# A change to a kernel

A Trainium2 kernel in Tile for eight cores. Each change is traced through the code before it is run; then its result is given, and at the end why.

## The inputs

From the reference program:

~~~python
kernel_name = 'mk_adj_preln_d4_adj_r2_61312c'
~~~

The reference program's inputs, by name, type and shape, before any split over the cores:

~~~text
x: bfloat16 [8, 1024, 256]
adj: bfloat16 [8, 1024, 1024]
nodemask: bfloat16 [8, 1024]
L0_gnn_Wqk: bfloat16 [256, 512]
L0_gnn_Wv: bfloat16 [256, 256]
L1_gnn_Wq: bfloat16 [256, 256]
L1_gnn_bq: bfloat16 [256]
L1_gnn_Wk: bfloat16 [256, 256]
L1_gnn_bk: bfloat16 [256]
L1_gnn_Wv: bfloat16 [256, 256]
L1_gnn_bv: bfloat16 [256]
L1_gnn_Wo: bfloat16 [256, 256]
L1_gnn_bo: bfloat16 [256]
L2_gnn_W1: bfloat16 [512, 256]
L2_gnn_b1: bfloat16 [512]
L2_gnn_gamma: bfloat16 [512]
L2_gnn_beta: bfloat16 [512]
L2_gnn_W2: bfloat16 [256, 512]
L2_gnn_b2: bfloat16 [256]
L3_gnn_Wq_w: bfloat16 [256, 256]
L3_gnn_Wq_b: bfloat16 [256]
L3_gnn_Wk_w: bfloat16 [256, 256]
L3_gnn_Wk_b: bfloat16 [256]
L3_gnn_Wv_w: bfloat16 [256, 256]
L3_gnn_Wv_b: bfloat16 [256]
~~~

## The kernel

This version passes the check below.

~~~python
from concourse import bass, mybir
from concourse.masks import make_identity
from concourse.replica_groups import get_cc_xor_peer_info
BF = mybir.dt.bfloat16
F32 = mybir.dt.float32
ALU = mybir.AluOpType
ACT = mybir.ActivationFunctionType
AX = mybir.AxisListType
ET = mybir.EngineType
N = 1024
D = 256
P = 128
T = N // P
H = 8
HD = D // H
L1_SCALE = 2.0 * HD ** -0.5
NEG = -3.0e38
EPS = 1e-5
LAG = 8
def input_shard_spec():
    b = ("core_a", "core_b", "hbm")
    return {"x": (b, None, None), "adj": (b, None, None), "nodemask": (b, None)}
def kernel(tc, ins, outs):
    nc = tc.nc
    with (
        tc.sbuf_pool(name="const", bufs=1) as cp,
        tc.sbuf_pool(name="work", bufs=3) as wp,
        tc.sbuf_pool(name="att", bufs=4) as ap_,
        tc.psum_pool(name="psS", bufs=2) as psS,
        tc.psum_pool(name="psB", bufs=4) as psB,
        tc.manual_schedule(engines={ET.PE, ET.Activation, ET.DVE, ET.Pool, ET.SP}),
    ):
        build(tc, nc, ins, outs[0], cp, wp, ap_, psS, psB)
PIECES = tuple((t, 1) for t in range(T))
def build(tc, nc, ins, out, cp, wp, ap_, psS, psB):
    x_in, adj_in, mask_in = ins["x"], ins["adj"], ins["nodemask"]
    V, S, G_, PE, SP = nc.vector, nc.scalar, nc.gpsimd, nc.tensor, nc.sync
    def ps_small(shape, dtype=F32):
        return psB.tile(shape, dtype, name="b")
    S.preload_act_table_set("natural_log_exp_and_others")
    xb = cp.tile([P, T, D], BF, name="xb", tag="t_xb_qT")
    xpm = cp.tile([P, T, D], BF, name="xpm", tag="t_xpm_h2")
    adjT = cp.tile([P, T, N], BF, name="adjT")
    adj = cp.tile([P, T, N], BF, name="adj", tag="t_adj_ev")
    wqkT = cp.tile([P, 4, D], BF, name="wqkT", tag="t_wqk_W1")
    w0 = cp.tile([P, 2, 2 * D], BF, name="w0", tag="t_w0_W2")
    adj_rows = adj_in[0].rearrange("(p t) k -> t p k", t=T)
    xb_src = x_in[0].rearrange("(t p) d -> p t d", p=P)
    SP.dma_start(out=xb[:, 0:4, :], in_=xb_src[:, 0:4, :])
    S.dma_start(out=xb[:, 4:8, :], in_=xb_src[:, 4:8, :])
    mrow = cp.tile([T, P], BF, name="mrow")
    S.dma_start(out=mrow[:], in_=mask_in[0].rearrange("(r p) -> r p", p=P))
    S.dma_start(out=w0[:], in_=ins["L0_gnn_Wqk"][:, :].rearrange("(a p) o -> p a o", p=P))
    for t in range(T):
        SP.dma_start_transpose(out=adjT[:, :, t * P:(t + 1) * P], in_=adj_rows[t])
    SP.dma_start(out=xpm[:], in_=x_in[0].rearrange("(p t) d -> p t d", t=T))
    def wT(name, rows, cols, tag=None):
        t = cp.tile([P, cols // P, rows], BF, name=name + "T", tag=tag or name + "T")
        SP.dma_start_transpose(out=t[:], in_=ins[name][:, :])
        return t
    WkT = wT("L1_gnn_Wk", D, D)
    WqT = wT("L1_gnn_Wq", D, D)
    adj_pm = adj_in[0].rearrange("(p t) k -> p t k", t=T)
    SP.dma_start(out=adj[:, 0:2, :], in_=adj_pm[:, 0:2, :])
    WvT = wT("L1_gnn_Wv", D, D)
    SP.dma_start(out=adj[:, 2:8, :], in_=adj_pm[:, 2:8, :])
    WoT = wT("L1_gnn_Wo", D, D)
    V3T = wT("L3_gnn_Wv_w", D, D)
    epsc = cp.tile([P, 1], F32, name="epsc")
    G_.memset(epsc[:], EPS)
    neghalf = cp.tile([P, 1], F32, name="neghalf")
    G_.memset(neghalf[:], -0.5)
    ident = cp.tile([P, P], BF, name="ident")
    make_identity(nc, ident[:])
    mpm = cp.tile([P, T], BF, name="mpm")
    G_.dma_start(out=mpm[:], in_=mask_in[0].rearrange("(p t) -> p t", t=T))
    vec = cp.tile([22, P], BF, name="vec")
    r = 0
    for v, n in [
        (ins["L1_gnn_bq"], 2), (ins["L1_gnn_bk"], 2), (ins["L1_gnn_bv"], 2),
        (ins["L2_gnn_b1"], 4), (ins["L2_gnn_gamma"], 4), (ins["L2_gnn_beta"], 4),
        (ins["L3_gnn_Wq_b"], 2), (ins["L3_gnn_Wk_b"], 2),
    ]:
        src = v[0, :] if len(v.shape) == 2 else v[:]
        G_.dma_start(out=vec[r:r + n, :], in_=src.rearrange("(r p) -> r p", p=P))
        r += n
    mpmf = cp.tile([P, T], F32, name="mpmf")
    G_.tensor_copy(mpmf[:], mpm[:])
    identf = cp.tile([P, P], F32, name="identf")
    make_identity(nc, identf[:])
    ones_mat = cp.tile([P, P], F32, name="ones_mat")
    G_.memset(ones_mat[:], 1.0)
    mean_mat = cp.tile([P, P], BF, name="mean_mat")
    G_.memset(mean_mat[:], 1.0 / 512)
    hmask = cp.tile([P, 4], F32, name="hmask")
    G_.memset(hmask[:], 0.0)
    for j in range(4):
        G_.memset(hmask[32 * j:32 * j + 32, j:j + 1], 1.0)
    def bc_load(name):
        t = cp.tile([P, D], BF, name=name + "_bc")
        G_.dma_start(out=t[:], in_=ins[name][:].partition_broadcast(P))
        return t
    Wq3 = cp.tile([P, 2, D], BF, name="Wq3")
    Wk3 = cp.tile([P, 2, D], BF, name="Wk3")
    NQ = 4
    qTz = cp.tile([P, 4, 2, NQ * P], BF, name="qTz")
    def rstd(dst, var, scale=1.0):
        S.activation(dst, var, ACT.Ln, bias=epsc[:], scale=scale)
        S.activation(dst, dst, ACT.Exp, scale=-0.5)
    def tr_pair(xn, hT, t, slots, eng="s"):
        ps = ps_small([P, 2, 2 * P], BF)
        for k in range(2):
            for a in range(2):
                PE.transpose(ps[:, a, k * P:(k + 1) * P], xn[:, t + k, a * P:(a + 1) * P], ident[:])
        if not slots:
            if eng == "v":
                V.tensor_scalar_max(hT[:, :, t * P:(t + 2) * P], ps[:], 0.0)
            else:
                S.activation(hT[:, :, t * P:(t + 2) * P], ps[:], ACT.Relu)
            return
        for a in range(2):
            o = hT[:, a, :].rearrange("p (q t) -> p t q", t=T)[:, t:t + 2, :]
            i = ps[:, a, :].rearrange("p (t q) -> p t q", t=2)
            if eng == "v":
                V.tensor_copy(o, i)
            else:
                S.copy(o, i)
    def tr_slot(xn, hT, t, n, eng):
        ps = ps_small([P, 2, n * P], BF)
        for k in range(n):
            for a in range(2):
                PE.transpose(ps[:, a, k * P:(k + 1) * P], xn[:, t + k, a * P:(a + 1) * P], ident[:])
        (V.tensor_copy if eng == "v" else S.copy)(hT[:, :, t * P:(t + n) * P], ps[:])
    def tr_pair_split(xn, hT, t):
        for a in range(2):
            ps = ps_small([P, 2, P], BF)
            for k in range(2):
                PE.transpose(ps[:, k, :], xn[:, t + k, a * P:(a + 1) * P], ident[:])
            o = hT[:, a, :].rearrange("p (q t) -> p t q", t=T)[:, t:t + 2, :]
            (V.tensor_copy if a else S.copy)(o, ps[:])
    def warm(n):
        ps = psS.tile([P, N], F32, name="s")
        for _ in range(n):
            PE.matmul(ps[:, 0:512], ident[:], xb[:, 0:2, :], start=True, stop=True)
    def stats_all(ts, src, mv):
        prev = None
        for t in ts:
            st = wp.tile([P, 6], F32, name="bnst", bufs=6)
            V.bn_stats(st[:], src(t))
            if prev is not None:
                V.bn_aggr(mv[:, prev[0], :], prev[1][:])
            prev = (t, st)
        V.bn_aggr(mv[:, prev[0], :], prev[1][:])
    def neg_mean(eng, nm, mv, rs, ts):
        if eng is V:
            V.scalar_tensor_tensor(nm[:, ts], mv[:, ts, 0], -1.0, rs[:, ts], ALU.mult, ALU.mult)
            return
        for t in range(ts.start, ts.stop):
            eng.tensor_scalar(nm[:, t:t + 1], mv[:, t, 0:1], rs[:, t:t + 1], -1.0, ALU.mult, ALU.mult)
    def relu_ln(dst, src, rs, nm, t):
        S.activation(dst, src, ACT.Relu, bias=nm[:, t:t + 1], scale=rs[:, t:t + 1])
    mv0 = cp.tile([P, T, 2], F32, name="mv0")
    rs0 = cp.tile([P, T], F32, name="rs0")
    xn0 = cp.tile([P, T, D], BF, name="xn0", tag="t_xn")
    hm = cp.tile([P, T, D], BF, name="hm", tag="t_hm_z2")
    h0T = cp.tile([P, 2, N], BF, name="h0T", tag="t_hT")
    nm0 = cp.tile([P, T], F32, name="nm0")
    maskT = cp.tile([P, T], F32, name="maskT")
    def hm0(eng, t):
        eng.tensor_scalar(hm[:, t, :], xn0[:, t, :], 0.0, maskT[:, t:t + 1], ALU.max, ALU.mult)
    def agg_mm(ps, t, js, first, last):
        for j in js:
            PE.matmul(
                ps, adjT[:, j, t * P:(t + 1) * P], hm[:, j, :], start=first and j == js[0], stop=last and j == js[-1]
            )
    def xn_v(t):
        V.tensor_scalar(
            xn0[:, t, :], xb[:, t, :], mv0[:, t, 0:1], rs0[:, t:t + 1], ALU.subtract, ALU.mult
        )
    xbt = lambda t: xb[:, t, :]
    stats_all(range(0, 4), xbt, mv0)
    rstd(rs0[:, 0:4], mv0[:, 0:4, 1])
    mps = ps_small([P, T], BF)
    PE.transpose(mps[:], mrow[:], ident[0:T, 0:T])
    wps = [ps_small([P, 2, D], BF) for _ in range(2)]
    for b in range(4):
        for a in range(2):
            PE.transpose(wps[b // 2][:, b % 2, a * P:(a + 1) * P], w0[:, a, b * P:(b + 1) * P], ident[:])
    stats_all(range(4, 6), xbt, mv0)
    neg_mean(V, nm0, mv0, rs0, slice(0, 4))
    V.tensor_copy(maskT[:], mps[:])
    stats_all(range(6, 8), xbt, mv0)
    for b in range(2):
        V.tensor_copy(wqkT[:, 2 * b:2 * b + 2, :], wps[b][:])
    relu_ln(xn0[:, 0, :], xb[:, 0, :], rs0, nm0, 0)
    relu_ln(xn0[:, 1, :], xb[:, 1, :], rs0, nm0, 1)
    rstd(rs0[:, 4:8], mv0[:, 4:8, 1])
    relu_ln(xn0[:, 2, :], xb[:, 2, :], rs0, nm0, 2)
    relu_ln(xn0[:, 3, :], xb[:, 3, :], rs0, nm0, 3)
    hm0(V, 0)
    hm0(V, 1)
    xn_v(4)
    xn_v(5)
    hm0(V, 4)
    hm0(V, 5)
    xn_v(6)
    hm0(V, 2)
    xn_v(7)
    hm0(V, 6)
    hm0(V, 7)
    hm0(V, 3)
    G_.memset(qTz[:], 0.0)
    G_.dma_start(out=w0[:, :, D:2 * D], in_=ins["L0_gnn_Wv"][:, :].rearrange("(a p) o -> p a o", p=P))
    bo_bc, b2_bc, bv3_bc = bc_load("L1_gnn_bo"), bc_load("L2_gnn_b2"), bc_load("L3_gnn_Wv_b")
    for w, n in ((Wq3, "L3_gnn_Wq_w"), (Wk3, "L3_gnn_Wk_w")):
        G_.dma_start(out=w[:], in_=ins[n][:, :].rearrange("(a p) d -> p a d", p=P))
    HT = cp.tile([P, T, N], BF, name="HT", tag="t_HT_wt3")
    HB = cp.tile([P, T, N], BF, name="HB", tag="t_HB_rr")
    x = cp.tile([P, T, D], F32, name="x")
    wl = cp.tile([P, T], F32, name="wl")
    be = cp.tile([P, T], F32, name="be")
    h0T_s = h0T[:].rearrange("p a (q t) -> p a t q", t=T)
    qts = {}
    warm(3)
    agg0 = psS.tile([P, N], F32, name="s")[:, 0:D]
    tr_pair(xn0, h0T, 0, False)
    agg_mm(agg0, 0, (0, 1), True, False)
    tr_pair(xn0, h0T, 2, False)
    agg_mm(agg0, 0, (4, 5), False, False)
    for a in range(2):
        ps = ps_small([P, D])
        for tb in range(2):
            PE.matmul(
                ps[:], wqkT[:, tb, a * P:(a + 1) * P], wqkT[:, 2 + tb, :], start=tb == 0, stop=tb == 1
            )
        S.copy(w0[:, a, 0:D], ps[:])
    tr_pair(xn0, h0T, 4, False)
    agg_mm(agg0, 0, (2, 6, 7, 3), False, True)
    tr_pair(xn0, h0T, 6, False, "v")
    def q_mm(t):
        ps = ps_small([P, D])
        for a in range(2):
            PE.matmul(ps[:], h0T_s[:, a, t, :], w0[:, a, 0:D], start=a == 0, stop=a == 1)
        qts[t] = wp.tile([P, D], F32, name="qt", tag="qt", bufs=3)
        S.activation(qts[t][:], ps[:], ACT.Copy, scale=mpmf[:, t:t + 1])
    v0 = {}
    def hb(eng, *es):
        for e in es:
            if eng is S:
                S.activation(HB[:, e, :], HT[:, e, :], ACT.Copy, scale=be[:, e:e + 1])
            else:
                eng.tensor_scalar(HB[:, e, :], HT[:, e, :], be[:, e:e + 1], 1.0, ALU.mult, ALU.mult)
    def v_mm(*ts):
        for t in ts:
            if t % 4 == 0:
                v0[t // 4] = psS.tile([P, 4, D], F32, name="s")
            for a in range(2):
                PE.matmul(v0[t // 4][:, t % 4, :], h0T_s[:, a, t, :], w0[:, a, D:2 * D], start=a == 0, stop=a == 1)
    def ht(*es):
        for e in es:
            V.tensor_scalar(
                HT[:, e, :], adjT[:, e, :], 0.0, 0.0, ALU.not_equal, ALU.add, accum_out=be[:, e:e + 1]
            )
    def be_inv(e):
        V.tensor_scalar_max(be[:, e:e + 4], be[:, e:e + 4], 1.0)
        V.reciprocal(be[:, e:e + 4], be[:, e:e + 4])
    agg1 = ps_small([P, D])[:]
    agg_mm(agg1, 1, tuple(range(T)), True, True)
    for t in range(3):
        q_mm(t)
    for t in range(T):
        ps = agg0
        if t == 1:
            ps = agg1
        elif t:
            ps = ps_small([P, D])[:] if t % 2 else psS.tile([P, N], F32, name="s")[:, 0:D]
            agg_mm(ps, t, tuple(range(T)), True, True)
        if t == 2:
            vps = ps_small([P, 22], BF)
            PE.transpose(vps[:], vec[:], ident[0:22, 0:22])
            vT = cp.tile([P, 22], F32, name="vT")
            S.copy(vT[:], vps[:])
        if 2 <= t < T - 1:
            q_mm(t + 1)
        if t == 4:
            hb(S, 2)
        junk = wp.tile([P, D], BF, name="junk", bufs=2)
        V.tensor_tensor_reduce(
            out=junk[:], in0=ps, in1=qts[t][:], scale=1.0 / 16, scalar=0.0,
            op0=ALU.mult, op1=ALU.add, accum_out=wl[:, t:t + 1],
        )
        if t == 1:
            ht(0, 1)
        if t == 2:
            ht(2, 3)
            be_inv(0)
            hb(G_, 0, 1, 3)
        if t in (3, 4):
            ht(2 * t - 2)
            ht(2 * t - 1)
    bqT, bkT, bvT = vT[:, 0:2], vT[:, 2:4], vT[:, 4:6]
    b1T, gamT, betT = vT[:, 6:10], vT[:, 10:14], vT[:, 14:18]
    b3qT = vT[:, 18:20]
    b3b = cp.tile([P, 2], BF, name="b3b")
    G_.tensor_copy(b3b[:], b3qT)
    wmx = cp.tile([P, 1], F32, name="wmx")
    V.reduce_max(wmx[:], wl[:], axis=AX.X)
    be_inv(4)
    hb(V, 7)
    hb(S, 6)
    hb(G_, 4, 5)
    v_mm(0, 1, 2, 3)
    psm = ps_small([P, P])
    PE.matmul(psm[:], wmx[:].to_broadcast([P, P]), identf[:], start=True, stop=True)
    v_mm(4, 5, 6, 7)
    ngm = cp.tile([P, 1], F32, name="ngm")
    V.tensor_reduce(ngm[:], psm[:], axis=AX.X, op=ALU.max, negate=True)
    we = cp.tile([P, T], F32, name="we")
    wes = cp.tile([P, 1], F32, name="wes")
    S.activation(we[:], wl[:], ACT.Exp, bias=ngm[:], scale=1.0, accum_out=wes[:])
    psz = ps_small([P, 1])
    PE.matmul(psz[:], ones_mat[:], wes[:], start=True, stop=True)
    sm = cp.tile([P, T], F32, name="sm")
    rz0 = cp.tile([P, 1], F32, name="rz0")
    V.reciprocal(rz0[:], psz[:])
    V.tensor_scalar_mul(sm[:], we[:], rz0[:])
    Gm = cp.tile([P, T, N], BF, name="Gm")
    left = [N - m * P for m in range(T)]
    def g_bank(*parts, ps=None):
        ps = ps_small([P, 512]) if ps is None else ps
        o = 0
        for n, (m, c0, w) in enumerate(parts):
            for e in range(T):
                PE.matmul(
                    ps[:, o:o + w], HT[:, e, m * P:(m + 1) * P], HB[:, e, c0:c0 + w], start=e == 0, stop=e == T - 1
                )
                if e < T - 1 or n < len(parts) - 1:
                    yield w / 2048
            o += w
        o = 0
        for m, c0, w in parts:
            S.copy(Gm[:, m, c0:c0 + w], ps[:, o:o + w])
            o += w
            left[m] -= w
            if left[m] == 0 and m < T - 1:
                SP.dma_start_transpose(out=Gm[:, m + 1:T, m * P:(m + 1) * P], in_=Gm[:, m, (m + 1) * P:N])
        yield w / 2048
    hn1 = cp.tile([P, T, D], BF, name="hn1", tag="t_xn")
    h1T = cp.tile([P, 2, N], BF, name="h1T", tag="t_hT")
    mv1 = cp.tile([P, T, 2], F32, name="mv1")
    rs1 = cp.tile([P, T], F32, name="rs1")
    nm1 = cp.tile([P, T], F32, name="nm1")
    kT = cp.tile([P, 2, N], BF, name="kT", tag="t_kT")
    qT = cp.tile([P, 2, N], BF, name="qT", tag="t_xb_qT")
    def nat(dst, m, half):
        return dst[:, m, :].rearrange("p (q t) -> p t q", t=T)[:, 4 * half:4 * half + 4, :]
    def proj(W, hT, m, half):
        ps = ps_small([P, 512])
        for a in range(2):
            PE.matmul(
                ps[:].rearrange("p (t q) -> p t q", t=4), W[:, a, m * P:(m + 1) * P], nat(hT, a, half),
                start=a == 0, stop=a == 1,
            )
        return ps
    def k_proj(W, bias, dst, hT, m, half, eng):
        ps = proj(W, hT, m, half)[:].rearrange("p (t q) -> p t q", t=4)
        if eng == "v":
            V.tensor_scalar_add(nat(dst, m, half), ps, bias[:, m:m + 1])
        else:
            S.activation(nat(dst, m, half), ps, ACT.Identity, bias=bias[:, m:m + 1])
    def q_proj(W, bias, dst, hT, m, half, eng):
        ps = proj(W, hT, m, half)
        o = dst[:, m, half * 512:(half + 1) * 512]
        if eng == "v":
            V.tensor_scalar_add(o, ps[:], bias[:, m:m + 1])
        else:
            S.activation(o, ps[:], ACT.Identity, bias=bias[:, m:m + 1])
    def q_strips(j, t, n):
        js = slice(32 * j, 32 * j + 32)
        b = (t % NQ) * P
        G_.dma_start(out=qTz[js, j, :, b:b + n * P], in_=qT[js, :, t * P:(t + n) * P])
    def q_mask(h):
        G_.tensor_scalar(
            qTz[:, h % 4, h // 4, 0:P], qT[:, h // 4, 0:P], hmask[:, h % 4:h % 4 + 1], 1.0, ALU.mult, ALU.mult
        )
    sts = {}
    def s_mm(u):
        t, h = u // H, u % H
        sts[u] = psS.tile([P, N], F32, name="s")
        for half in range(2):
            hs = slice(half * 512, (half + 1) * 512)
            PE.matmul(sts[u][:, hs], qTz[:, h % 4, h // 4, (t % NQ) * P:(t % NQ + 1) * P], kT[:, h // 4, hs], start=True, stop=True)
    bst = {}
    def ln1_add(*ts):
        for k in ts:
            V.scalar_tensor_tensor(
                x[:, k, :], v0[k // 4][:, k % 4, :], sm[:, k:k + 1], xpm[:, k, :], ALU.mult, ALU.add
            )
    def ln1_add_pool(k):
        S.activation(x[:, k, :], v0[k // 4][:, k % 4, :], ACT.Copy, scale=sm[:, k:k + 1])
        G_.tensor_add(x[:, k, :], x[:, k, :], xpm[:, k, :])
    def ln1_hv(*ks):
        for k in ks:
            V.tensor_scalar(hn1[:, k, :], x[:, k, :], mv1[:, k, 0:1], rs1[:, k:k + 1], ALU.subtract, ALU.mult)
        for k in ks:
            V.tensor_scalar_max(hn1[:, k, :], hn1[:, k, :], 0.0)
    def ln1_bn(t):
        for k in (t, t + 1):
            bst[k] = wp.tile([P, 6], F32, name="bnst", bufs=6)
            V.bn_stats(bst[k][:], x[:, k, :])
    def ln1_ag(t):
        for k in (t, t + 1):
            V.bn_aggr(mv1[:, k, :], bst[k][:])
        rstd(rs1[:, t:t + 2], mv1[:, t:t + 2, 1])
    def ln1_h(t):
        neg_mean(G_, nm1, mv1, rs1, slice(t, t + 2))
        for k in (t, t + 1):
            relu_ln(hn1[:, k, :], x[:, k, :], rs1, nm1, k)
    dnc = cp.tile([P, T], F32, name="dnc")
    dnr = cp.tile([P, N], F32, name="dnr")
    dn_ps = []
    def dn_part(t):
        if t == 0:
            dn_ps.append(ps_small([P, T]))
        for e in range(T):
            PE.matmul(
                dn_ps[0][:, t:t + 1], HT[:, e, t * P:(t + 1) * P], adjT[:, e, 0:1], start=e == 0, stop=e == T - 1
            )
    dnw = cp.tile([P, 2, T], F32, name="dnw")
    def dn_col():
        V.tensor_single_scalar(dnw[:, 1, :], dnw[:, 0, :], 0.0, ALU.is_gt)
        V.tensor_scalar_max(dnc[:], dnw[:, 0, :], 1e-37)
        V.reciprocal(dnc[:], dnc[:])
        G_.tensor_mul(dnc[:], dnc[:], dnw[:, 1, :])
    def dn_row(half):
        ps = ps_small([P, 512])
        for k in range(4):
            t = half * 4 + k
            PE.matmul(
                ps[:, k * P:(k + 1) * P], dnc[:, t:t + 1].to_broadcast([P, P]), identf[:], start=True, stop=True
            )
            if k == 3:
                S.copy(dnr[:, half * 512:(half + 1) * 512], ps[:])
            yield 0.26
    M3 = cp.tile([P, 2, D], BF, name="M3")
    b3T = cp.tile([P, 2], F32, name="b3T")
    c1 = cp.tile([P, D], F32, name="c1")
    bvb = cp.tile([P, 2, P], BF, name="bvb")
    G_.tensor_copy(bvb[:], bvT.unsqueeze(2).to_broadcast([P, 2, P]))
    def fold_mm(ps):
        for m in range(2):
            for o in range(2):
                PE.matmul(
                    ps[:, 512 + m * D:512 + (m + 1) * D], Wq3[:, o, m * P:(m + 1) * P], Wk3[:, o, :],
                    start=o == 0, stop=o == 1,
                )
        for a in range(2):
            PE.matmul(ps[:, 0:D], bvb[:, a, :], WoT[:, a, :], start=a == 0, stop=a == 1)
        for m in range(2):
            for o in range(2):
                PE.matmul(
                    ps[:, D + m:D + m + 1], Wk3[:, o, m * P:(m + 1) * P], b3b[:, o:o + 1], start=o == 0, stop=o == 1
                )
    def fold_copy(ps):
        S.copy(c1[:], ps[:, 0:D])
        S.copy(b3T[:], ps[:, D:D + 2])
        S.copy(M3[:], ps[:, 512:1024].rearrange("p (m d) -> p m d", m=2))
    def c1_jobs():
        pool_jobs.append(lambda: G_.tensor_add(c1[:], c1[:], bo_bc[:]))
        for t in range(T):
            pool_jobs.append(lambda t=t: G_.tensor_add(x[:, t, :], x[:, t, :], c1[:]))
    def q_late(m):
        q_proj(WqT, bqT, qT, h1T, m, 1, "s")
        yield 0.5
    for t in range(4, T):
        ln1_add_pool(t)
    g0 = g_bank((0, 0, 512))
    for _ in g0:
        pass
    for t in range(T):
        dn_part(t)
    ln1_add(0, 1)
    ln1_bn(0)
    ln1_add(2)
    ln1_ag(0)
    ln1_add(3)
    ln1_bn(2)
    ln1_h(0)
    ln1_ag(2)
    ln1_bn(4)
    S.copy(dnw[:, 0, :], dn_ps[0][:])
    neg_mean(G_, nm1, mv1, rs1, slice(2, 4))
    ln1_ag(4)
    relu_ln(hn1[:, 2, :], x[:, 2, :], rs1, nm1, 2)
    ln1_bn(6)
    v1 = cp.tile([P, T, H, HD + 1], BF, name="v1", tag="t_v")
    G_.memset(v1[:, :, :, HD:HD + 1], 1.0)
    W2c = cp.tile([P, 4, D + 1], BF, name="W2c")
    gb = cp.tile([P, 2, 4, P], BF, name="gb", tag="t_hm_z2")
    gamb, betb = gb[:, 0], gb[:, 1]
    G_.tensor_copy(betb, betT.unsqueeze(2).to_broadcast([P, 4, P]))
    G_.tensor_scalar_mul(gamb, gamT.unsqueeze(2).to_broadcast([P, 4, P]), 1.0 / 512)
    G_.memset(W2c[:, :, D:D + 1], 1.0 / 512)
    def v_proj(kt2, eng):
        ps = ps_small([P, 2, D])
        for k in range(2):
            for a in range(2):
                PE.matmul(
                    ps[:, k, :], h1T[:, a, (2 * kt2 + k) * P:(2 * kt2 + k + 1) * P], WvT[:, a, :], start=a == 0, stop=a == 1
                )
        o, i = v1[:, 2 * kt2:2 * kt2 + 2, :, 0:HD], ps[:].rearrange("p k (h d) -> p k h d", h=H)
        if eng == "v":
            at(now[0] + 1, V.tensor_copy, o, i)
        else:
            S.copy(o, i)
    ln1_ag(6)
    relu_ln(hn1[:, 3, :], x[:, 3, :], rs1, nm1, 3)
    ln1_hv(4, 5)
    ln1_hv(6, 7)
    tr_pair(hn1, h1T, 0, True, "v")
    fold = psS.tile([P, N], F32, name="s")
    fold_mm(fold)
    warm(2)
    tr_pair(hn1, h1T, 2, True)
    warm(1)
    tr_pair(hn1, h1T, 4, True)
    warm(1)
    tr_pair_split(hn1, h1T, 6)
    k_proj(WkT, bkT, kT, h1T, 0, 0, "s")
    k_proj(WkT, bkT, kT, h1T, 0, 1, "s")
    fold_copy(fold)
    ps = proj(WqT, h1T, 0, 0)
    for h in range(4):
        V.tensor_scalar(
            qTz[:, h, 0, 0:P], ps[:, 0:P], bqT[:, 0:1], hmask[:, h:h + 1], ALU.add, ALU.mult
        )
    S.activation(qT[:, 0, 0:512], ps[:], ACT.Identity, bias=bqT[:, 0:1])
    s_mm(0)
    s_mm(1)
    dn_col()
    q_proj(WqT, bqT, qT, h1T, 1, 0, "s")
    k_proj(WkT, bkT, kT, h1T, 1, 0, "s")
    W1T = wT("L2_gnn_W1", 2 * D, D, "t_wqk_W1")
    W2T = wT("L2_gnn_W2", D, 2 * D, "t_w0_W2")
    wt = cp.tile([P, 2, D], F32, name="wt")
    w2g = {}
    def w2_col(hb_, step):
        if step == 0:
            w2g[hb_] = wp.tile([P, D], F32, name="w2g", tag="qt", bufs=3)
            G_.tensor_scalar_mul(w2g[hb_][:], W2T[:, hb_, :], gamT[:, hb_:hb_ + 1])
        else:
            G_.tensor_sub(W2c[:, hb_, 0:D], w2g[hb_][:], wt[:, 0, :])
    def w2_fold():
        ps = ps_small([P, 2, D])
        for k, l in ((0, gamb), (1, betb)):
            for hb_ in range(4):
                PE.matmul(ps[:, k, :], l[:, hb_, :], W2T[:, hb_, :], start=hb_ == 0, stop=hb_ == 3)
            if k:
                S.copy(wt[:], ps[:])
                for hb_ in range(4):
                    slow_jobs.insert(2 * hb_, lambda hb_=hb_: w2_col(hb_, 0))
                    slow_jobs.insert(2 * hb_ + 1, lambda hb_=hb_: w2_col(hb_, 1))
            yield 0.52
    h2 = cp.tile([P, T, D], BF, name="h2", tag="t_xpm_h2")
    mv2 = cp.tile([P, T, 2], F32, name="mv2")
    rs2 = cp.tile([P, T, 2], F32, name="rs2")
    pts, ptTs, pvs, pbank, tmp = {}, {}, {}, {}, {}
    def unit(u):
        t = u // H
        prod = ap_.tile([P, N], F32, name="prod")
        mx = wp.tile([P, 2], F32, name="mx", bufs=6)
        V.tensor_tensor_reduce(
            out=prod[:], in0=sts[u][:], in1=adj[:, t, :], scale=L1_SCALE, scalar=NEG,
            op0=ALU.mult, op1=ALU.max, accum_out=mx[:, 0:1],
        )
        G_.tensor_scalar(mx[:, 1:2], mx[:, 0:1], -1.0, 1.0, ALU.mult, ALU.mult)
        if u % 2 == 0:
            pts[u // 2] = ap_.tile([P, 2, N], BF, name="pt", bufs=3)
        pt = pts[u // 2]
        S.activation(pt[:, u % 2, :], prod[:], ACT.Exp, bias=mx[:, 1:2], scale=1.0)
        if u % 2 and u < NU - 1:
            ptT = ap_.tile([P, 16, P], BF, name="ptT", bufs=4)
            ptTs[u // 2] = ptT
            SP.dma_start_transpose(out=ptT[:], in_=pt[:].rearrange("p a k -> p (a k)"))
    def pv_unit(u):
        t, h = u // H, u % H
        if h == 0:
            pbank[t] = ps_small([P, 512])
            pvs[t] = pbank[t][:, 0:H * (HD + 1)].rearrange("p (h d) -> p h d", h=H)
        ptT = ptTs[u // 2]
        for kb in range(T):
            PE.matmul(
                pvs[t][:, h], ptT[:, (u % 2) * T + kb, :], v1[:, kb, h, :], start=kb == 0, stop=kb == T - 1
            )
    def late(t):
        return t >= T - 3
    def fin_r(t):
        rz = wp.tile([P, H], F32, name="rz")
        V.reciprocal(rz[:], pvs[t][:, :, HD])
        tmp[t] = rz
    def fin_a(t):
        if t >= T - 2:
            fin_r(t)
        rz = tmp[t]
        ctx = wp.tile([P, D], BF, name="ctx")
        V.tensor_tensor(
            ctx[:].rearrange("p (h d) -> p h d", h=H), pvs[t][:, :, 0:HD],
            rz[:].unsqueeze(2).to_broadcast([P, H, HD]), op=ALU.mult,
        )
        tmp[t] = ctx
    def fin_b(t, eng="s"):
        ctx = tmp[t]
        cps = pbank[t][:, 384:512].bitcast(BF).rearrange("p (a q) -> p a q", a=2)
        for a in range(2):
            PE.transpose(cps[:, a, :], ctx[:, a * P:(a + 1) * P], ident[:])
        ctxT = wp.tile([P, 2, P], BF, name="ctxT")
        (V.tensor_copy if eng == "v" else S.copy)(ctxT[:], cps)
        tmp[t] = ctxT
    def fin_c(t):
        ctxT = tmp[t]
        ops = pbank[t][:, 0:D]
        for a in range(2):
            PE.matmul(ops, ctxT[:, a, :], WoT[:, a, :], start=a == 0, stop=a == 1)
        tmp[t] = ops
    def fin_c2(t):
        V.tensor_tensor(x[:, t, :], tmp[t], x[:, t, :], op=ALU.add)
    def fin_d(t):
        st = wp.tile([P, 6], F32, name="bnst", bufs=6)
        V.bn_stats(st[:], x[:, t, :])
        tmp[t] = st
    def fin_e(t):
        V.bn_aggr(mv2[:, t, :], tmp[t][:])
        r0 = rs2[:, t, 0:1]
        if late(t):
            rstd(r0, mv2[:, t, 1:2])
        else:
            pool_jobs.append(lambda: pool_rstd(t))
            for k in range(2):
                pool_jobs.append(lambda k=k: pool_h2(t, k))
            slow_jobs.append(lambda: fin_g(t))
            slow_jobs.append(lambda: fin_h(t))
    def pool_rstd(t):
        r0 = rs2[:, t, 0:1]
        G_.tensor_scalar(r0, mv2[:, t, 1:2], 1.0, EPS, ALU.mult, ALU.add)
        G_.tensor_tensor(r0, r0, neghalf[:], op=ALU.pow)
        G_.tensor_scalar(rs2[:, t, 1:2], mv2[:, t, 0:1], -1.0, 1.0, ALU.mult, ALU.mult)
    def pool_h2(t, step):
        if step == 0:
            G_.tensor_scalar(h2[:, t, :], x[:, t, :], rs2[:, t, 1:2], rs2[:, t, 0:1], ALU.add, ALU.mult)
        else:
            G_.tensor_scalar_max(h2[:, t, :], h2[:, t, :], 0.0)
    def fin_f1(t):
        tmp[t] = wp.tile([P, D], F32, name="xc", tag="qt", bufs=3)
        V.tensor_scalar(tmp[t][:], x[:, t, :], mv2[:, t, 0:1], 0.0, ALU.subtract, ALU.max)
    def fin_f2(t):
        V.tensor_scalar_mul(h2[:, t, :], tmp[t][:], rs2[:, t, 0:1])
    def fin_g(t):
        G_.tensor_add(x[:, t, :], x[:, t, :], h2[:, t, :])
    def fin_h(t):
        G_.tensor_add(x[:, t, :], x[:, t, :], b2_bc[:])
    NU = T * H
    jobs = {}
    pool_jobs, slow_jobs = [], []
    def at(u, fn, *args):
        jobs.setdefault(u, []).append((fn, args))
    fills = [g_bank((0, 512, 512)), g_bank((1, 128, 512))]
    fills += [g_bank((1, 640, 384), (3, 896, 128)), q_late(0), q_late(1), dn_row(0), g_bank((2, 256, 512)), dn_row(1)]
    fills += [g_bank((2, 768, 256), (6, 768, 256)), w2_fold(), g_bank((3, 384, 512)), g_bank((4, 512, 512))]
    fills += [g_bank((5, 640, 384), (7, 896, 128))]
    def q_strip_job(*args):
        pool_jobs.append(lambda: q_strips(*args))
    ended = [-9, -9]
    cur = []
    credit = [0.0]
    def fill(u, budget):
        credit[0] = min(credit[0] + budget, max(budget, 0.5))
        while credit[0] > 0:
            if not cur:
                if not fills or u < ended[-2] + 4:
                    return
                cur.append(fills.pop(0))
            c = next(cur[0], None)
            if c is None:
                ended.append(u)
                cur.clear()
            else:
                credit[0] -= c
    now = [0]
    at(0, k_proj, WkT, bkT, kT, h1T, 1, 1, "s")
    for h, u in ((4, 1), (5, 1), (6, 2), (7, 3)):
        at(u, q_mask, h)
    for n in range(4):
        at(n + 3, v_proj, n, "vsss"[n])
    for j in range(4):
        at(3, q_strip_job, j, 1, 1)
        at(7, q_strip_job, j, 2, 2)
        at(24, q_strip_job, j, 4, 2)
        at(33, q_strip_job, j, 6, 2)
    at(8, c1_jobs)
    room = [0.38] * (NU + 16)
    for t in range(T - 1):
        last = t * H + 7 + LAG
        for fn, d, r in (
            (fin_r, 1, 0.1), (fin_a, 2, 0.3), (fin_b, 3, -0.13), (fin_c, 5, -0.26), (fin_c2, 6, 0.3), (fin_d, 7, 0.3), (fin_e, 8, 0)
        ):
            if last + d < NU:
                at(last + d, fn, t)
                room[last + d] += r
    for u in range(5, NU):
        jobs.setdefault(u, []).insert(0, (fill, (u, room[u])))
    oP = {}
    pieces = [(0, hf, j) for j in range(5) for hf in range(2)]
    pieces += [(1, hf, j) for j in range(5) for hf in range(2)]
    pieces += [(dd, hf, j) for j in range(5, T) for hf in range(2) for dd in range(2)]
    def conv1(n):
        for _ in range(n):
            dd, hf, j = pieces.pop(0)
            if dd == 0 and j == 0:
                oP[0, hf] = ps_small([P, 512])[:]
            if (dd, hf, j) == (1, 0, 0):
                st = psS.tile([P, N], F32, name="s")
                for k in range(2):
                    oP[1, k] = st[:, k * 512:(k + 1) * 512]
            PE.matmul(
                oP[dd, hf], h2[:, j, dd * P:(dd + 1) * P], Gm[:, j, hf * 512:(hf + 1) * 512],
                start=j == 0, stop=j == T - 1,
            )
    for u in range(NU):
        now[0] = u
        unit(u)
        if 1 <= u < NU - 1:
            s_mm(u + 1)
        if u >= LAG:
            for v in (u - LAG,) if u < NU - 2 else (2 * u - NU - LAG + 2, 2 * u - NU - LAG + 3):
                pv_unit(v)
        done = 0
        while done < len(jobs.get(u, [])):
            fn, args = jobs[u][done]
            fn(*args)
            done += 1
        if u < NU - 1 and (pool_jobs or slow_jobs):
            (pool_jobs or slow_jobs).pop(0)()
        if u >= 54 and not fills and not cur and u % 2 == 0:
            conv1(2)
    assert not fills and not cur and not pool_jobs
    wt3 = cp.tile([P, T, N], BF, name="wt3", tag="t_HT_wt3")
    for j in range(T):
        SP.dma_start(
            out=wt3[16 * j:16 * j + 16, :, :], in_=adjT[:, j, :]
        )
    ptL = ap_.tile([P, 16, P], BF, name="ptT", bufs=4)
    ptTs[NU // 2 - 1] = ptL
    tr = psS.tile([P, 2, T, P], BF, name="s")
    def pe_tr(u, split):
        k = u % 2
        for kb in range(T):
            PE.transpose(tr[:, k, kb, :], pts[u // 2][:, k, kb * P:(kb + 1) * P], ident[:])
        n = T // 2 if split else T
        V.tensor_copy(ptL[:, 8 * k:8 * k + n, :], tr[:, k, 0:n])
        if split:
            S.copy(ptL[:, 8 * k + n:8 * k + 8, :], tr[:, k, n:T])
    a, b, c = T - 3, T - 2, T - 1
    fin_a(b)
    fin_f1(a)
    conv1(len(pieces) - 21)
    pe_tr(NU - 2, False)
    fin_b(b, "v")
    pv_unit(NU - 6)
    pv_unit(NU - 5)
    conv1(1)
    fin_f2(a)
    pe_tr(NU - 1, True)
    fin_c(b)
    fin_c2(b)
    pv_unit(NU - 2)
    pv_unit(NU - 4)
    pv_unit(NU - 3)
    pv_unit(NU - 1)
    fin_a(c)
    conv1(2)
    fin_b(c)
    fin_d(b)
    fin_e(b)
    conv1(2)
    fin_c(c)
    fin_c2(c)
    fin_d(c)
    fin_f1(b)
    fin_e(c)
    fin_f2(b)
    fin_f1(c)
    fin_f2(c)
    conv1(len(pieces))
    for job in slow_jobs:
        job()
    for t in (a, b):
        fin_g(t)
        fin_h(t)
    oT = cp.tile([P, 2, N], BF, name="oT", tag="t_xb_qT")
    rr = cp.tile([P, 8, N], BF, name="rr", tag="t_HB_rr")
    z2 = cp.tile([P, T, D], BF, name="z2", tag="t_hm_z2")
    sv = cp.tile([P, T, 2], F32, name="sv")
    sr = cp.tile([P, T], F32, name="sr")
    for half in range(2):
        hs = slice(half * 512, (half + 1) * 512)
        for dd in range(2):
            V.tensor_mul(oT[:, dd, hs], oP[dd, half], dnr[:, hs])
    def w1_mm(m, half):
        hs = slice(half * 512, (half + 1) * 512)
        ps = ps_small([P, 512])
        for a in range(2):
            PE.matmul(ps[:], W1T[:, a, m * P:(m + 1) * P], oT[:, a, hs], start=a == 0, stop=a == 1)
        if m == 2 and half == 0:
            V.tensor_scalar(rr[:, m, hs], ps[:], b1T[:, m:m + 1], 0.0, ALU.add, ALU.max)
        else:
            S.activation(rr[:, m, hs], ps[:], ACT.Relu, bias=b1T[:, m:m + 1])
        (G_ if m == 0 else V).tensor_mul(rr[:, 4 + m, hs], rr[:, m, hs], rr[:, m, hs])
    def z_pair(t, ps):
        for k in range(2):
            ts_ = slice((t + k) * P, (t + k + 1) * P)
            for hb_ in range(4):
                PE.matmul(ps[k][:, 0:D + 1], rr[:, hb_, ts_], W2c[:, hb_, :], start=hb_ == 0, stop=hb_ == 3)
        for k in range(2):
            ts_ = slice((t + k) * P, (t + k + 1) * P)
            for n, hb_ in enumerate((1, 2, 3, 0)):
                PE.matmul(
                    ps[k][:, D + 1:D + 2], rr[:, 4 + hb_, ts_], mean_mat[:, 0:1], start=n == 0, stop=n == 3
                )
        for k in range(2):
            V.tensor_copy(sv[:, t + k, :], ps[k][:, D:D + 2])
    def z_var(t):
        nv = wp.tile([P, 2], F32, name="nv")
        V.tensor_mul(nv[:], sv[:, t:t + 2, 0], sv[:, t:t + 2, 0])
        for k in range(2):
            V.tensor_scalar(sv[:, t + k, 1:2], sv[:, t + k, 1:2], nv[:, k:k + 1], 0.0, ALU.subtract, ALU.max)
        rstd(sr[:, t:t + 2], sv[:, t:t + 2, 1])
    def z_norm(t, ps):
        for k in range(2):
            V.scalar_tensor_tensor(
                z2[:, t + k, :], ps[k][:, 0:D], sr[:, t + k:t + k + 1], wt[:, 1, :], ALU.mult, ALU.add
            )
    def warm_b(n):
        ps = psS.tile([P, N], F32, name="s")
        for _ in range(n):
            PE.matmul(ps[:, 0:512], ident[:], Gm[:, 0, 0:512], start=True, stop=True)
    for m in range(4):
        w1_mm(m, 0)
    for m in range(4):
        w1_mm(m, 1)
    fin_g(c)
    fin_h(c)
    zps = {}
    for g in range(4):
        if g >= 2:
            zps[g] = [ps_small([P, D + 2])[:] for _ in range(2)]
        else:
            st = psS.tile([P, 2, 512], F32, name="s")
            zps[g] = [st[:, k, :] for k in range(2)]
        z_pair(2 * g, zps[g])
        z_var(2 * g)
        if g:
            z_norm(2 * g - 2, zps[g - 1])
    z_norm(6, zps[3])
    warm_b(4)
    hn3 = cp.tile([P, T, D], BF, name="hn3", tag="t_xn")
    h3T = cp.tile([P, 2, N], BF, name="h3T", tag="t_hT")
    mv3 = cp.tile([P, T, 2], F32, name="mv3")
    rs3 = cp.tile([P, T], F32, name="rs3")
    nm3 = cp.tile([P, T], F32, name="nm3")
    st3 = {}
    def conv2(t):
        ps = ps_small([P, D])
        for j in range(T):
            PE.matmul(ps[:], Gm[:, j, t * P:(t + 1) * P], z2[:, j, :], start=j == 0, stop=j == T - 1)
        V.scalar_tensor_tensor(x[:, t, :], ps[:], dnc[:, t:t + 1], x[:, t, :], ALU.mult, ALU.add)
        st3[t] = wp.tile([P, 6], F32, name="bnst", bufs=6)
        V.bn_stats(st3[t][:], x[:, t, :])
    def ln3_pair(t):
        for k in (t, t + 1):
            V.bn_aggr(mv3[:, k, :], st3[k][:])
        rstd(rs3[:, t:t + 2], mv3[:, t:t + 2, 1])
        neg_mean(G_, nm3, mv3, rs3, slice(t, t + 2))
        for k in (t, t + 1):
            relu_ln(hn3[:, k, :], x[:, k, :], rs3, nm3, k)
    q3 = cp.tile([P, 2, N], BF, name="q3", tag="t_xb_qT")
    v3 = cp.tile([P, T, D + 1], BF, name="v3", tag="t_v")
    G_.memset(v3[:, :, D:D + 1], 1.0)
    def ln3_a(t):
        V.bn_aggr(mv3[:, t, :], st3[t][:])
        rstd(rs3[:, t:t + 1], mv3[:, t, 1:2])
        st3[t] = wp.tile([P, D], F32, name="xc", tag="qt", bufs=3)
        V.tensor_scalar(st3[t][:], x[:, t, :], mv3[:, t, 0:1], 0.0, ALU.subtract, ALU.max)
    def ln3_b(t):
        V.tensor_scalar_mul(hn3[:, t, :], st3[t][:], rs3[:, t:t + 1])
    def q3_proj(m, half):
        ps = ps_small([P, 512])
        cs = slice(half * 512, (half + 1) * 512)
        for a in range(2):
            PE.matmul(ps[:], M3[:, a, m * P:(m + 1) * P], h3T[:, a, cs], start=a == 0, stop=a == 1)
        S.activation(q3[:, m, cs], ps[:], ACT.Identity, bias=b3T[:, m:m + 1])
    for t in range(T):
        conv2(t)
        if t in (1, 3, 5):
            ln3_pair(t - 1)
        if t in (4, 6):
            tr_slot(hn3, h3T, t - 4, 2, "s")
        if t == 6:
            ln3_a(6)
    ln3_b(6)
    tr_slot(hn3, h3T, 4, 2, "s")
    q3_proj(0, 0)
    ln3_a(7)
    q3_proj(1, 0)
    ln3_b(7)
    def scores3(q, g):
        qs = slice(q * 256, (q + 1) * 256)
        ks = slice(g * 4, g * 4 + 4)
        st = psS.tile([P, 4, 256], F32, name="s")
        for kk in range(4):
            kt = g * 4 + kk
            for a in range(2):
                PE.matmul(st[:, kk, :], h3T[:, a, kt * P:(kt + 1) * P], q3[:, a, qs], start=a == 0, stop=a == 1)
        ex = wp.tile([P, 4, 256], BF, name="ex", tag="ex", bufs=2)
        S.activation(ex[:], st[:], ACT.Exp)
        V.tensor_mul(wt3[:, ks, qs], ex[:], wt3[:, ks, qs])
    def v3_proj(k2, eng):
        ps = ps_small([P, 2, D])
        for k in range(2):
            kt = 2 * k2 + k
            for a in range(2):
                PE.matmul(ps[:, k, :], h3T[:, a, kt * P:(kt + 1) * P], V3T[:, a, :], start=a == 0, stop=a == 1)
        (V.tensor_copy if eng == "v" else S.copy)(v3[:, 2 * k2:2 * k2 + 2, 0:D], ps[:])
    v3_proj(0, "v")
    v3_proj(1, "s")
    tr_slot(hn3, h3T, 6, 1, "v")
    scores3(0, 0)
    tr_slot(hn3, h3T, 7, 1, "v")
    scores3(1, 0)
    v3_proj(2, "s")
    for t in range(T):
        G_.tensor_add(x[:, t, :], x[:, t, :], bv3_bc[:])
    evA = cp.tile([P, 8, 4, D], BF, name="evA", tag="t_HB_rr")
    evB = cp.tile([P, 8, 4, D], BF, name="evB", tag="t_adj_ev")
    ev = []
    for t0, n in PIECES:
        e = (evB if t0 >= 4 else evA)[:].rearrange("p r t d -> p (r t d)")
        o = t0 % 4 * 8 * D
        ev.append(e[:, o:o + 8 * n * D].rearrange("p (r f) -> p r f", r=8))
    oq = cp.tile([P, T * D], BF, name="oq", tag="t_xpm_h2")
    out_v = out[:, :, :].rearrange("b (p t) d -> p b t d", t=T)
    with tc.collective(replica_groups=[list(range(8))], shared_outs=[evA[:], evB[:]], sems=9) as cc:
        def pv3(t):
            ps = ps_small([P, D + 1])
            for kt in range(T):
                PE.matmul(ps[:], wt3[:, kt, t * P:(t + 1) * P], v3[:, kt, :], start=kt == 0, stop=kt == T - 1)
            rz = wp.tile([P, 1], F32, name="rz3")
            V.reciprocal(rz[:], ps[:, D:D + 1])
            V.scalar_tensor_tensor(
                oq[:, t * D:(t + 1) * D], ps[:, 0:D], rz[:], x[:, t, :], ALU.mult, ALU.add
            )
            for q, (t0, n) in enumerate(PIECES):
                if t == t0 + n - 1:
                    send(q)
        def send(q):
            t0, n = PIECES[q]
            mine = oq[:, t0 * D:(t0 + n) * D]
            if q >= 6:
                own(S, q)
            for arm in tc.SwitchCoreId([ET.Pool], n=128):
                r = arm.logical % 8
                if r == 0:
                    if q == 0:
                        cc.wait_entry_barrier(synchronizes=[ev[q]])
                else:
                    to = get_cc_xor_peer_info(arm.logical, r)
                    cc.remote_dma(
                        ev[q][:, r, :], mine, remote_sem=cc.sems[q], pid=to.peer_pid,
                        routing_id=to.peer_routing_id, dma_engine_mask=to.peer_dma_mask, local_sem=cc.sems[8],
                    )
        def own(eng, q):
            t0, n = PIECES[q]
            mine = oq[:, t0 * D:(t0 + n) * D]
            eng.dma_start(out=out_v[:, 0, t0:t0 + n, :], in_=mine.rearrange("p (t d) -> p t d", t=n))
        def store(q):
            t0, n = PIECES[q]
            if q < 6:
                own(SP, q)
            for arm in tc.SwitchCoreId([ET.Pool, ET.SP], n=128):
                if arm.logical % 8 == 0:
                    inc = sum(
                        bin(get_cc_xor_peer_info(arm.logical + r, r).peer_dma_mask).count("1") for r in range(1, 8)
                    )
                    cc.wait_inc(cc.sems[q], inc, acquire=[ev[q]])
                    for bs in (slice(1, 4), slice(4, 8)):
                        SP.dma_start(
                            out=out_v[:, bs, t0:t0 + n, :],
                            in_=ev[q][:, bs, :].rearrange("p b (t d) -> p b t d", t=n),
                        )
        scores3(0, 1)
        v3_proj(3, "v")
        scores3(1, 1)
        q3_proj(0, 1)
        pv3(0)
        q3_proj(1, 1)
        pv3(1)
        scores3(2, 0)
        pv3(2)
        store(0)
        scores3(2, 1)
        pv3(3)
        store(1)
        scores3(3, 0)
        pv3(4)
        store(2)
        scores3(3, 1)
        pv3(5)
        store(3)
        pv3(6)
        pv3(7)
        for q in range(4, 8):
            store(q)
        for arm in tc.SwitchCoreId([ET.Pool], n=128):
            r = arm.logical % 8
            if r:
                mask = get_cc_xor_peer_info(arm.logical, r).peer_dma_mask
                cc.wait_inc(
                    cc.sems[8], len(PIECES) * bin(mask).count("1"), acquire_for_writing=[oq[:]], block_collective=True
                )
~~~

## The check

Each version is built for the chip and then run in the instruction-level simulator with its race detector on. The run must end, and the outputs must be finite and agree with the reference within bounds. A version can fail by a data race, a semaphore race, a deadlock, NaN or inf, wrong values, a read of memory that it has not written, or a refusal by the build. The simulator fills memory that was never written with NaN and refuses most reads of bytes that still belong to an earlier tile. Tile gives a tile its slot at its first write; tiles of one tag take their slots in the order in which the code first writes them, while other ready work may be reordered; a deadlock over slots is found when the kernel is built.

## Change 1, to the kernel above

~~~diff
--- before.py
+++ after.py
@@ -608,6 +608,21 @@
             rz[:].unsqueeze(2).to_broadcast([P, H, HD]), op=ALU.mult,
         )
         tmp[t] = ctx
+    def fin_ab(t, a, eng):
+        hs = slice(4 * a, 4 * a + 4)
+        if a == 0:
+            tmp[t] = wp.tile([P, H], F32, name="rz"), wp.tile([P, D], BF, name="ctx"), wp.tile([P, 2, P], BF, name="ctxT")
+        rz, ctx, ctxT = tmp[t]
+        V.reciprocal(rz[:, hs], pvs[t][:, hs, HD])
+        V.tensor_tensor(
+            ctx[:].rearrange("p (h d) -> p h d", h=H)[:, hs], pvs[t][:, hs, 0:HD],
+            rz[:, hs].unsqueeze(2).to_broadcast([P, 4, HD]), op=ALU.mult,
+        )
+        cps = pbank[t][:, 384:512].bitcast(BF).rearrange("p (a q) -> p a q", a=2)
+        PE.transpose(cps[:, a, :], ctx[:, a * P:(a + 1) * P], ident[:])
+        (V.tensor_copy if eng == "v" else S.copy)(ctxT[:, a, :], cps[:, a, :])
+        if a:
+            tmp[t] = ctxT
     def fin_b(t, eng="s"):
         ctx = tmp[t]
         cps = pbank[t][:, 384:512].bitcast(BF).rearrange("p (a q) -> p a q", a=2)
@@ -753,18 +768,19 @@
     tr = psS.tile([P, 2, T, P], BF, name="s")
     def pe_tr(u, split):
         k = u % 2
+        n = T // 2 if split else T
         for kb in range(T):
-            PE.transpose(tr[:, k, kb, :], pts[u // 2][:, k, kb * P:(kb + 1) * P], ident[:])
-        n = T // 2 if split else T
+            PE.transpose(tr[:, k if kb < n else 1 - k, kb, :], pts[u // 2][:, k, kb * P:(kb + 1) * P], ident[:])
         V.tensor_copy(ptL[:, 8 * k:8 * k + n, :], tr[:, k, 0:n])
         if split:
-            S.copy(ptL[:, 8 * k + n:8 * k + 8, :], tr[:, k, n:T])
+            S.copy(ptL[:, 8 * k + n:8 * k + 8, :], tr[:, 1 - k, n:T])
     a, b, c = T - 3, T - 2, T - 1
     fin_a(b)
     fin_f1(a)
     conv1(len(pieces) - 21)
     pe_tr(NU - 2, False)
     fin_b(b, "v")
+    fin_ab(c, 0, "v")
     pv_unit(NU - 6)
     pv_unit(NU - 5)
     conv1(1)
@@ -773,21 +789,21 @@
     fin_c(b)
     fin_c2(b)
     pv_unit(NU - 2)
+    conv1(1)
     pv_unit(NU - 4)
     pv_unit(NU - 3)
     pv_unit(NU - 1)
-    fin_a(c)
     conv1(2)
-    fin_b(c)
+    fin_ab(c, 1, "s")
     fin_d(b)
     fin_e(b)
+    fin_f1(b)
     conv1(2)
     fin_c(c)
     fin_c2(c)
+    fin_f2(b)
     fin_d(c)
-    fin_f1(b)
     fin_e(c)
-    fin_f2(b)
     fin_f1(c)
     fin_f2(c)
     conv1(len(pieces))
@@ -801,19 +817,22 @@
     z2 = cp.tile([P, T, D], BF, name="z2", tag="t_hm_z2")
     sv = cp.tile([P, T, 2], F32, name="sv")
     sr = cp.tile([P, T], F32, name="sr")
-    for half in range(2):
+    def o_mul(half, c0, w):
+        for dd in range(2):
+            V.tensor_mul(
+                oT[:, dd, half * 512 + c0:half * 512 + c0 + w], oP[dd, half][:, c0:c0 + w],
+                dnr[:, half * 512 + c0:half * 512 + c0 + w],
+            )
+    def w1_mm(ps, m, half, c0, w):
+        hs = slice(half * 512 + c0, half * 512 + c0 + w)
+        for a in range(2):
+            PE.matmul(ps[:, c0:c0 + w], W1T[:, a, m * P:(m + 1) * P], oT[:, a, hs], start=a == 0, stop=a == 1)
+    def w1_out(ps, m, half):
         hs = slice(half * 512, (half + 1) * 512)
-        for dd in range(2):
-            V.tensor_mul(oT[:, dd, hs], oP[dd, half], dnr[:, hs])
-    def w1_mm(m, half):
-        hs = slice(half * 512, (half + 1) * 512)
-        ps = ps_small([P, 512])
-        for a in range(2):
-            PE.matmul(ps[:], W1T[:, a, m * P:(m + 1) * P], oT[:, a, hs], start=a == 0, stop=a == 1)
         if m == 2 and half == 0:
-            V.tensor_scalar(rr[:, m, hs], ps[:], b1T[:, m:m + 1], 0.0, ALU.add, ALU.max)
+            V.tensor_scalar(rr[:, m, hs], ps, b1T[:, m:m + 1], 0.0, ALU.add, ALU.max)
         else:
-            S.activation(rr[:, m, hs], ps[:], ACT.Relu, bias=b1T[:, m:m + 1])
+            S.activation(rr[:, m, hs], ps, ACT.Relu, bias=b1T[:, m:m + 1])
         (G_ if m == 0 else V).tensor_mul(rr[:, 4 + m, hs], rr[:, m, hs], rr[:, m, hs])
     def z_pair(t, ps):
         for k in range(2):
@@ -843,10 +862,20 @@
         ps = psS.tile([P, N], F32, name="s")
         for _ in range(n):
             PE.matmul(ps[:, 0:512], ident[:], Gm[:, 0, 0:512], start=True, stop=True)
+    o_mul(0, 0, 256)
+    o_mul(0, 256, 256)
+    o_mul(1, 0, 512)
+    wide = psS.tile([P, N], F32, name="s")
+    w1p = [wide[:, 0:512], wide[:, 512:1024], ps_small([P, 512])[:], ps_small([P, 512])[:]]
+    for c0 in (0, 256):
+        for m in range(4):
+            w1_mm(w1p[m], m, 0, c0, 256)
+            if c0:
+                w1_out(w1p[m], m, 0)
     for m in range(4):
-        w1_mm(m, 0)
-    for m in range(4):
-        w1_mm(m, 1)
+        ps = ps_small([P, 512])[:]
+        w1_mm(ps, m, 1, 0, 512)
+        w1_out(ps, m, 1)
     fin_g(c)
     fin_h(c)
     zps = {}
~~~

### Trace

1. The diff in order.
   - Hunk 1 adds `fin_ab(t, a, eng)`: reciprocal, scale, one transpose and one copy for heads 4a to 4a+3. It touches `pvs[t]`, columns 384:512 of `pbank[t]`, and work tags `rz`, `ctx` and `ctxT`.
   - Hunk 2 (first part) changes `pe_tr`: with `split`, blocks 4 to 7 go to the other half of `tr`.
   - Hunk 2 (second part) inserts `fin_ab(c, 0, "v")` after `fin_b(b, "v")`.
   - Hunk 3 adds a `conv1(1)`, replaces `fin_a(c)` and `fin_b(c)` by `fin_ab(c, 1, "s")`, and moves `fin_f1(b)` and `fin_f2(b)` earlier.
   - Hunk 4 replaces the `oT` loop by `o_mul`, and splits `w1_mm` into `w1_mm` and `w1_out`.
   - Hunk 5 issues `o_mul` three times, takes a `wide` tile from psS and two banks from psB, and runs half 0 in two column chunks.

2. `pe_tr`. `tr` is `[P, 2, 8, 128]` bf16, so each k is 8·128·2 = 2048 bytes, one bank. Unit 62 (k=0, no split) writes `tr[:, 0, 0:8]`, all of which `V.tensor_copy` reads. Unit 63 (k=1, split, n=4) writes `tr[:, 1, 0:4]` for kb 0 to 3 and `tr[:, 0, 4:8]` for kb 4 to 7. Does the rewrite of bank 0 catch unit 62's copy? It is a write after a read of the same tile, stated in that order, and Tile tracks it. Unit 63 then reads `tr[:, 1, 0:4]` on V and `tr[:, 0, 4:8]` on S, exactly what was written, in two banks. Destinations `ptL[:, 8:12]` and `ptL[:, 12:16]` match blocks 0 to 3 and 4 to 7. Closed.

3. `fin_ab` operands. `rz[:, hs]` is [P, 4]; `pvs[t][:, hs, HD]` is [P, 4] in PSUM; the product has one PSUM input and one SBUF input, writing 128 bf16 columns of `ctx`. Heads 0 to 3 fill columns 0 to 127 and heads 4 to 7 fill 128 to 255, which are the transposed slices for a=0 and a=1. The `cps` region starts at fp32 column 384, beyond the last head column 8·33 = 264. By the Trainium skill's PSUM page a bf16 transpose clears the bank's bits and not its data; every head is a complete group with its own start flag, so finished heads keep their values. The operands are legal.

4. Who writes the heads that `fin_ab(c, 0, "v")` reads? c = 7, whose units are 56 to 63, NU = 64, LAG = 8. In the main loop, `for v in (u - LAG,) if u < NU - 2 else (2 * u - NU - LAG + 2, 2 * u - NU - LAG + 3)`:
   - u = 8 gives v = 0.
   - u = 61 gives v = 53.
   - u = 62 gives 124 − 64 − 8 + 2 = 54, and 55.
   - u = 63 gives 126 − 70 = 56, and 57.
   
   So when the loop ends, tile 7 has heads 0 and 1 (units 56, 57), and `pbank[7]` was made at unit 56.

5. The tail issues the other heads by hand. `pv_unit(NU - 6)` is unit 58, head 2; `pv_unit(NU - 5)` is unit 59, head 3; `NU - 4` to `NU - 1` are heads 4 to 7. The new order reads `fin_b(b, "v")`, `fin_ab(c, 0, "v")`, `pv_unit(NU - 6)`, `pv_unit(NU - 5)`. `fin_ab(c, 0)` has hs = 0:4, so its first instruction, `V.reciprocal(rz[:, hs], pvs[t][:, hs, HD])`, reads columns 32, 65, 98 and 131 of the bank. Columns 98 and 131 belong to heads 2 and 3, whose matmuls come only afterwards in the code.

6. Could another line write head 2 or 3 of `pvs[7]` earlier? Only `pv_unit` writes `pvs`, and `fin_b` and `fin_c` write `pbank[t]` for their own t; between unit 56 and this point they run for other tiles (`fin_b(b)` is tile 6). Could scheduling move the matmuls ahead? The kernel runs under `manual_schedule` for all five engines, and dependencies follow the order of the code: the read precedes the write, so the tracker makes the matmuls wait for the read and not the reverse. Columns 66 to 131 of this tile are unwritten when DVE reads them. The psB pool has four slots and has cycled many times, so those bytes still belong to an earlier tile; if not, they were never written. The check refuses either read.

7. `fin_ab(c, 1, "s")` reads heads 4 to 7 after `pv_unit(NU - 1)`, `NU - 2`, `NU - 4` and `NU - 3`, so its own range is complete. It sits on the right side of its writers.

8. `conv1` counts. `pieces` has 32 entries; `conv1(len(pieces) - 21)` leaves 21. Then 1, 1, 2, 2 are taken, leaving 15 for the last call. Pieces with j of 5 or more are the last 12, so none is reached before `fin_f2(c)`. Closed.

9. The moves of `fin_f1(b)` and `fin_f2(b)`. `fin_d(b)` puts the stats tile in `tmp[6]`, `fin_e(b)` reads it and writes `mv2` and, since `late(6)` holds, `rs2`; only then does `fin_f1(b)` replace `tmp[6]`. `fin_f2(b)` reads that. In order.

10. `o_mul` and `w1_mm`. Half 0 is covered by 0:256 and 256:512, half 1 by 512 columns, for both dd. `wide` follows the `oP[1]` tile and `tr` in psS; `oP[1]` is last read by `o_mul(1, 0, 512)`, issued before `wide` is written, so its slot frees. Two psB banks for m = 2 and 3 have `pbank[6]` and the others free by then. In each bank the c0 = 256 group starts after the c0 = 0 group finished; the start flag clears bits and no data, so columns 0:256 survive until `w1_out` reads 512 columns. Closed.

11. Weighing. Everything except the placement of `fin_ab(c, 0, "v")` holds. That call reads two heads of tile 7 before any matmul writes them, on every schedule, and it is met ahead of the later hunks. The forecast is a refused read of unwritten or earlier-tile PSUM bytes at the first reciprocal of `fin_ab`.

Verdict before the run: it reads memory that it has not written, or goes out of bounds (chance of passing: 3 in 100).

### Result

The version read memory that it had not written, or went out of bounds.

~~~text
concourse.bass_interp.WorkerFailure: Worker process crashed during simulation: 1 (exit code 1), 2 (exit code 1), 3 (exit code 1), 4 (exit code 1), 5 (exit code 1), 6 (exit code 1), 7 (exit code 1), 8 (exit code 1)
Worker 1 raised RuntimeError: Attempt to read data for psum tensor b_2135 (id: 139) accessed memory that's potentially conflicting with
- b_1784 (line 39, id: 120)
(The other workers' errors are in this exception's `raised`, and on stderr.)
~~~

## Trying a fix

Steps 4 to 6 found it: the read of `b_2135`, likely `pbank[7]`, meets bytes still belonging to `b_1784`, because `fin_ab(c, 0, "v")` precedes units 58 and 59. The call must follow `pv_unit(NU - 5)`; that keeps its four-head split and the early half.

~~~diff
--- before.py
+++ after.py
@@ -781,7 +781,7 @@
     pe_tr(NU - 2, False)
     fin_b(b, "v")
-    fin_ab(c, 0, "v")
     pv_unit(NU - 6)
     pv_unit(NU - 5)
+    fin_ab(c, 0, "v")
     conv1(1)
     fin_f2(a)
~~~

Units 56 to 59 now all precede the first `fin_ab`, so its four heads are written. Its transpose uses columns from 384 on, clear of heads 4 to 7, whose groups start afresh. `rz`, `ctx` and `ctxT` have three slots each. The remaining risk is a fault that the first one hid, in the reused half of `tr` or the `wide` tile's slot; both have their readers stated before the reuse, so a pass is likely. Chance of passing: 90 in 100.

The patched version passed the check.

The patched version passed, which confirms the order of calls as the fault, and the check found no second one behind it; it was not run on a chip. The patch cures the fault by placing the writers of heads 2 and 3 before their reader. It gives up only starting the first half ahead of units 58 and 59. Moving both `pv_unit` lines ahead of `fin_b(b, "v")` would supply the same order.

## Why change 1 failed

The rule comes from the check: a read of PSUM bytes still belonging to an earlier tile is refused, so every head in a slice must be written before the slice is read. Before the change, `fin_a(c)` stood after `pv_unit(NU - 1)`, behind all eight heads of tile 7.

A chip would be harmed too (not run): the code order lets DVE read first, so heads 2 and 3 of tile 7 would be built from stale PSUM. The Trainium skill's PSUM page states that PSUM data is never reset within a process, so old bytes stay until something writes over them.

The trace in hindsight. The forecast before the run was right, and steps 4 to 6 decided it. Step 6 left open whether the bytes were an earlier tile's or never written; the message settles it as an earlier tile's. The counts of step 8, 32 pieces, 21 left, then 15, hold when recounted. Step 3 has a slip of one that changes nothing: the last head column is 263, and 264 is the first free column.

To carry over. When a finishing step is split by heads and moved earlier, list the units already issued when each half is called, and check that every head its slice reads is among them.
